# A change to a kernel

A Trainium2 kernel in raw Bass. Each change is traced through the code before it is run; then its result is given, and at the end why.

## The inputs

From the reference program:

~~~python
kernel_name = 'mk_conv_attn_hybrid_d2_conv_nchw256_r4_ddac19'
~~~

The reference program's inputs, by name, type and shape:

~~~text
x: float32 [4, 64, 56, 56]
L0_conv_w1c: float32 [32, 64]
L0_conv_b1c: float32 [32]
L0_conv_w2c: float32 [32, 64]
L0_conv_b2c: float32 [32]
L0_conv_w3c: float32 [64, 64]
L0_conv_b3c: float32 [64]
L0_conv_bn1_g: float32 [32]
L0_conv_bn1_b: float32 [32]
L0_conv_bn1_m: float32 [32]
L0_conv_bn1_v: float32 [32]
L0_conv_cw1: float32 [32, 32]
L0_conv_bn2_g: float32 [32]
L0_conv_bn2_b: float32 [32]
L0_conv_bn2_m: float32 [32]
L0_conv_bn2_v: float32 [32]
L0_conv_cw2: float32 [8, 32]
L0_conv_cw2_b: float32 [8]
L1_attn_att_w: float32 [192]
L1_attn_z_w: float32 [64, 128]
L1_attn_z_b: float32 [64]
L1_attn_r_w: float32 [64, 128]
L1_attn_r_b: float32 [64]
L1_attn_f_w: float32 [64, 128]
L1_attn_f_b: float32 [64]
L1_ffn_Wg: float32 [64, 8]
L1_ffn_bg: float32 [8]
L1_ffn_W1: float32 [8, 64, 256]
L1_ffn_b1: float32 [8, 256]
L1_ffn_W2: float32 [8, 256, 64]
L1_ffn_b2: float32 [8, 64]
~~~

## The kernel

This version passes the check below. Parts that the changes do not touch are left out, as marked.

~~~python
from contextlib import ExitStack
import numpy as np
import concourse.bass as bass
from concourse import mybir
F32 = mybir.dt.float32
F16 = mybir.dt.float16
ALU = mybir.AluOpType
ACT = mybir.ActivationFunctionType
AX = mybir.AxisListType
B, C, H, W = 4, 64, 56, 56
PIX = H * W
PAIRS = B // 2
# ... lines 13 to 18 left out
CH = ROWS * W
NCH = H // ROWS
# ... lines 21 to 25 left out
BANK = 512
# ... lines 27 to 30 left out
    at, out = 0, {}
# ... lines 32 to 42 left out
def conv_prepare(nc, x, consts, tok_c, cst, tok, x1, x2p, x3st, x3_dram, x3_sent):
    with ExitStack() as ctx:
        def sb(name, shape, dt=F32):
            return ctx.enter_context(nc.sbuf_tensor(name, shape, dt))
        def sem(name):
            return ctx.enter_context(nc.semaphore(name))
# ... lines 49 to 60 left out
        psx = ctx.enter_context(nc.psum_tensor("cp_psx", [128, 2, 4, BANK], F32))
# ... lines 62 to 80 left out
        def mat(name, i=0, n=128):
            a = CONV_COLS[name][0] + i * n
            return cst[:, a:a + n]
        with nc.Block() as block:
# ... lines 85 to 104 left out
            def _(v):
# ... lines 106 to 111 left out
                v.tensor_copy(half[:, 0:1], vec("mhalf"))
                v.tensor_copy(half[:, 1:2], vec("mhalf"))
                v.tensor_scalar(bnv[:, 0:1], vec("v1"), EPS, None, ALU.add)
                v.tensor_scalar(bnv[:, 1:2], vec("v2"), EPS, None, ALU.add).then_inc(var_ready, 1)
# ... lines 116 to 124 left out
                v.tensor_scalar(cwt[:, :], mat("cw1"), tmp[:, 1:2], None, ALU.mult).then_inc(bn_ready, 1)
                v.wait_ge(cw_turned, 1)
                v.tensor_copy(mat("cw1"), psx[:, 1, 0, 0:128]).then_inc(cw_copied, 1)
# ... lines 128 to 141 left out
                v.tensor_scalar(var[:, :], var[:, :], EPS, None, ALU.add).then_inc(var_ready, 1)
                v.wait_ge(rstd_ready, 2)
                for t in range(PAIRS):
                    v.tensor_scalar(xn[:, t, :], xin[:, t, :], gm[:, t, 0:1], rstd[:, t:t + 1],
                                    ALU.subtract, ALU.mult).then_inc(xn_ready, 1)
# ... lines 147 to 161 left out
            def _(act):
# ... lines 163 to 165 left out
                for k in range(NCH):
                    act.wait_ge(conv_done, k + 1)
                    ps = psx[:, k % 2, :, 0:CH]
# ... lines 169 to 179 left out
            def _(pe):
                pe.wait_ge(c_in, 16)
                pe.wait_ge(bn_ready, 1)
                pe.transpose(psx[:, 1, 0, 0:128], cwt[:, :], mat("ident")).then_inc(cw_turned, 1)
# ... lines 184 to 186 left out
                for k in range(NCH):
# ... lines 188 to 191 left out
                    for o, name, i in ((0, "w1", 0), (1, "w2", 0), (2, "w3", 0), (3, "w3", PAIRS)):
                        for t in range(PAIRS):
                            if k == 0 and o == 0:
                                pe.wait_ge(xn_ready, t + 1)
                            part = slice(64 * t, 64 * t + 64)
                            ins = pe.matmul(psx[part, k % 2, o, 0:CH], mat(name, i + t)[:, part],
                                            xn[:, t, k * CH:(k + 1) * CH], start=True, stop=True,
                                            tile_position=(0, 64 * t))
                    ins.then_inc(conv_done, 1)
def conv_main(nc, x, cst, front, win, x3_dram, x3_sent, conv_out, tres_in, last_in, early_added):
    with ExitStack() as ctx:
        def sb(name, shape, dt=F32):
            return ctx.enter_context(nc.sbuf_tensor(name, shape, dt))
        def psum(name, shape):
            return ctx.enter_context(nc.psum_tensor(name, shape, F32))
        def sem(name):
            return ctx.enter_context(nc.semaphore(name))
# ... lines 209 to 219 left out
        rden = sb("cm_rden", [128, CH])
# ... lines 221 to 254 left out
        def mat(name, n=128):
            a = CONV_COLS[name][0]
            return cst[:, a:a + n]
# ... lines 258 to 268 left out
        with nc.Block() as block:
# ... lines 270 to 302 left out
            def _(pool):
# ... lines 304 to 325 left out
                for t in range(PAIRS):
                    pool.wait_ge(tres_in[t], 32)
                    pool.tensor_tensor(tres[:, t, early], tres[:, t, early], xa[:, t, early],
                                       ALU.add).then_inc(early_added, 1)
            @block.vector
            def _(v):
                def running(s):
                    c, k = divmod(s, STEPS)
                    v.wait_ge(logit_out, s + 1)
                    if k == 0:
                        if c >= 2:
                            v.wait_ge(rot_done, 2 * (c - 1))
                        v.tensor_scalar(top[:, c % 2, :], ps_lg[:, 0:CH], lane_bias(s), None,
                                        ALU.add).then_inc(run_done, 1)
                    else:
                        v.wait_ge(run_done, s)
                        v.scalar_tensor_tensor(out=top[:, c % 2, :], in0=ps_lg[:, 0:CH], scalar=lane_bias(s),
                                               in1=top[:, c % 2, :], op0=ALU.add, op1=ALU.max).then_inc(run_done, 1)
# ... lines 344 to 349 left out
                def product(s, hs):
# ... lines 351 to 361 left out
                    v.tensor_tensor(prod[:, hs, :, 0:CH].rearrange("p s (r c) -> p s r c", c=W),
                                    ev.rearrange("p s (r c) -> p s r c", c=W), wv, ALU.mult).then_inc(prod_done, 1)
                v.memset(hid[96:128, 1, :, :], 0.0).then_inc(lanes_done, 1)
                v.memset(rden_d[:, :, :], 0.0).then_inc(lanes_done, 1)
                for T in TURNS:
                    c = chunk_at(T, MUL_D)
                    if c is not None:
                        v.wait_ge(wide_out, c + 1)
                        v.tensor_tensor(cout[:, :, :], cout[:, :, :],
                                        rden[:, :].unsqueeze(1).broadcast_to([128, 2, CH]),
                                        ALU.mult).then_inc(out_done, 1)
# ... lines 373 to 387 left out
            def _(act):
# ... lines 389 to 414 left out
                def sums_out(c):
# ... lines 416 to 420 left out
                def place(c):
# ... lines 422 to 426 left out
                    for q in range(NQ):
                        part = slice(32 * q, 32 * q + 32)
                        ins = act.copy(rden_d[part, q, :], rden_q[part, :, :].rearrange("p h n -> p (h n)"))
                    ins.then_inc(rden_placed, 1)
                def widened(c):
# ... lines 432 to 434 left out
                    act.copy(rden[:, :], ps_lg[:, 0:CH]).then_inc(wide_out, 1)
# ... lines 436 to 455 left out
            def _(pe):
                def hidden(s):
# ... lines 458 to 461 left out
                    for q in range(n):
                        for b in range(B):
                            rows = slice(32 * b, 32 * b + 32)
                            ins = pe.matmul(ps_hid[32 * q:32 * q + 32, b, 0:CH], mat("cw1")[rows, 32 * b:32 * b + 32],
                                            diff[rows, s % ND, q, :], start=True, stop=True,
                                            tile_position=(32 * b, 32 * q))
                    ins.then_inc(hid_done, 1)
                def logits(s):
                    c, k = divmod(s, STEPS)
# ... lines 471 to 477 left out
                    for b in range(B):
                        ins = pe.matmul(ps_lg[32 * b:32 * b + 32, 0:CH], mat("cw2", 32), hid[:, s % 2, b, :],
                                        start=True, stop=True, tile_position=(0, 32 * b))
                    ins.then_inc(logit_done, 1)
                def rotate(c, turn):
# ... lines 483 to 485 left out
                    pe.matmul(ps_lg[:, 0:CH], mat("rot1" if turn else "rot2"), top[:, c % 2, :], start=True,
                              stop=True).then_inc(rot_done, 1)
                def widen(c, T):
                    pe.wait_ge(run_done, min(N, T - 1))
                    pe.wait_ge(rden_placed, c + 1)
                    pe.matmul(ps_lg[:, 0:CH], mat("tap_sum_all"), rden_d[:, :, :].rearrange("p q n -> p (q n)"),
                              start=True, stop=True).then_inc(wide_done, 1)
                    pe.wait_ge(wide_out, c + 1)
                def sums(s, hs):
                    c, k = divmod(s, STEPS)
# ... lines 496 to 500 left out
                    for r in range(4):
                        ins = pe.matmul(ps_acc[32 * r:32 * r + 32, hs, 0:CH + EXT], mat("tap_in", 32),
                                        prod[:, hs, r, :], start=(k == 0), stop=(k == STEPS - 1),
                                        tile_position=(0, 32 * r))
# ... lines 505 to 522 left out
NT = -(-PIX // TT)
# ... lines 524 to 528 left out
EP = E // 2
BACK = 13
NORM = 112
TOK_COLS, TOK_N = columns([
    ("ident", 128), ("centre", 128), ("drop", 128), ("wx", 3 * 128), ("wa", 3 * C), ("den", 128), ("fold", C), ("tvec", 12)])
FFN_COLS, FFN_N = columns([
    ("w1", E * HID), ("w2", HT * C), ("b1", HT), ("b2", EP), ("wg", 2 * E), ("bg", 2 * E), ("rank", 2 * E),
    ("spread", 2 * EP * 128)])
TVEC = {n: i for i, n in enumerate(["keep", "one", "wa", "wb", "wc", "bz", "br", "bf"])}
# ... lines 538 to 541 left out
def columns_of(k):
    return slice(k * CH, (k + 1) * CH) if isinstance(k, int) else bass.ds(k * CH, CH)
# ... lines 544 to 547 left out
def attention(nc, tok, tres, xa, xhat, xT, xs, vh, vl, wa, attn, early_added, last_in, t1_dram, in_t, rden_dram):
    with ExitStack() as ctx:
        def sb(name, shape, dt=F32):
            return ctx.enter_context(nc.sbuf_tensor(name, shape, dt))
        def psum(name, shape):
            return ctx.enter_context(nc.psum_tensor(name, shape, F32))
        def sem(name):
            return ctx.enter_context(nc.semaphore(name))
# ... lines 556 to 570 left out
        rden = sb("at_rden", [128, CH])
        halves = sb("at_halves", [DP, 2, DN])
        den = sb("at_den", [DP, DN])
        var = sb("at_var", [128, PAIRS, 2 * NT])
        rstd = sb("at_rstd", [128, PAIRS, 2 * NT])
        mhalf = sb("at_mhalf", [128, 2 * NT])
        flat = attn[:, :, :].rearrange("p b n -> p (b n)")
# ... lines 578 to 583 stand in the diff
        SL = (NT + 1) // 2
        LAG = 2
        folded = sem("at_folded")
        added = sem("at_added")
        stored = [sem(f"at_stored{t}") for t in range(PAIRS)]
# ... lines 589 to 592 left out
        mhalf_set = sem("at_mhalf_set")
# ... lines 594 to 605 left out
        rough_done = sem("at_rough_done")
        rough_max = sem("at_rough_max")
        top_done = sem("at_top_done")
        top_turned = sem("at_top_turned")
# ... lines 610 to 615 stand in the diff
        sums_out = sem("at_sums_out")
        gathered = sem("at_gathered")
        den_summed = sem("at_den_summed")
        inverted = sem("at_inverted")
        rden_sent = sem("at_rden_sent")
        rden_in = sem("at_rden_in")
        prob_zero = sem("at_prob_zero")
        def mat(name, i=0, n=128):
            a = TOK_COLS[name][0] + i * n
            return tok[:, a:a + n]
# ... lines 626 to 642 left out
        def before(b, q, n):
            return (b - 1, NCH + q - n) if isinstance(q, int) and q < n else (b, q - n)
        def turn_bank(t, g):
            return ps_m[:, g % 2, :] if t == 0 else ps_s[:, 0, g % 2, :]
        def back_bank(t, g):
# ... lines 648 to 653 stand in the diff
            tiles = group_tiles(g)
            return slice(tiles[0] * TT, tiles[0] * TT + sum(tile_tokens(n) for n in tiles))
        def first_bank(k):
            return ps_s[:, k % 4 // 2, k % 2, 0:CH]
        with nc.Block() as block:
            @block.sync
            def _(sp):
# ... lines 661 to 664 left out
                def stack(t):
                    sp.wait_ge(stored[t], 16)
                    sp.wait_ge(split, NG + t)
                    for i in range(2):
                        part = slice(64 * i, 64 * i + 64)
                        sp.dma_start(xs[0:64, 2 * t + i, :], hi[t][part, :]).then_inc(spread[2 * t + i], 16)
                        sp.dma_start(xs[64:128, 2 * t + i, :], lo[t][part, :]).then_inc(spread[2 * t + i], 16)
                def maxima(b, q):
                    sp.wait_ge(top_half, q + (b * NCH + 1))
                    sp.dma_start(vh[127:128, b, columns_of(q)].rearrange("p (a t) -> p a t", t=NORM),
                                 mrow[:, :]).then_inc(top_in, 16)
                def denominators(m, k, n):
# ... lines 677 to 689 stand in the diff
                    if i >= 2:
                        denominators(*divmod(i - 2, NCH), i - 2)
                    maxima(*divmod(i, NCH))
                    if i == 0:
# ... lines 694 to 697 left out
                for i in range(B * NCH - 2, B * NCH):
                    denominators(*divmod(i, NCH), i)
                sp.wait_ge(top_in, 16 * B * NCH)
                sp.wait_ge(rden_in, 16 * B * NCH)
            @block.gpsimd
            def _(pool):
                pool.memset(mhalf[:, :], -0.5).then_inc(mhalf_set, 1)
                pool.wait_ge(mhalf_set, 1)
                for t in range(PAIRS):
                    for g in range(NG):
                        w = group_rows(g)
                        rows = slice(2 * GROUP * g, min(2 * NT, 2 * GROUP * (g + 1)))
# ... lines 710 to 715 stand in the diff
                    if g == 0:
                        pe.wait_ge(early_added, t + 1)
                    if g == (PIX - CH) // (GROUP * TT):
                        pe.wait_ge(added, t + 1)
                    if g >= 2:
                        pe.wait_ge(turned_out, t * NG + g - 1)
                    for n in group_tiles(g):
                        w = tile_tokens(n)
                        ins = pe.matmul(turn_bank(t, g)[0:w, (n % GROUP) * 128:(n % GROUP) * 128 + 128],
                                        tres[:, t, n * TT:n * TT + w], mat("centre"), start=True, stop=True)
                    ins.then_inc(turned, 1)
                def turn_back(t, g):
# ... lines 728 to 732 left out
                    for n in group_tiles(g):
                        w = tile_tokens(n)
                        ins = pe.transpose(back_bank(t, g)[:, (n % GROUP) * TT:(n % GROUP) * TT + w],
                                           xT[0:w, t, n, :], mat("ident")[0:w, 0:w])
                    ins.then_inc(back, 1)
                def project(b, k, bank):
                    pe.matmul(bank, proj[:, b % 2, :], xhat[:, b // 2, columns_of(k)],
                              start=True, stop=True).then_inc(v_done, 1)
                def rough_scores(b, q, i, par, e):
                    a, kb = divmod(e, NCH)
                    begin = b == 0 and isinstance(q, int) and q == 0
# ... lines 744 to 747 left out
                    elif e == PROJECT_BANK and not begin and before(b, q, 1)[0] in range(B - 1):
                        pe.wait_ge(vl_done, i + NCH)
                    start = q * CH + a * NORM
                    queries = slice(start, start + NORM) if isinstance(q, int) else bass.ds(start, NORM)
                    pe.matmul(ps_m[0:NORM, e % RB, 0:CH], vh[:, b, queries], xs[:, b, kb * CH:(kb + 1) * CH],
                              start=True, stop=True).then_inc(rough_done, 1)
                def scores(m, k, n, par, s, a):
                    if a == 0 and s < SL - 1 and not (isinstance(n, int) and n == 0 and s < 2):
# ... lines 756 to 758 left out
                    for h, half in enumerate((vh, vl)):
                        ins = pe.matmul(ps_s[0:w, (s + par) % 2, a, 0:CH], xs[:, m, t * TT:t * TT + w],
                                        half[:, m, columns_of(k)], start=(h == 0), stop=(h == 1))
                    if a == len(tiles(s)) - 1:
                        ins.then_inc(score_done, 1)
                def sums(m, n, s, a):
                    if a == 0:
                        if s == 0 and isinstance(n, int) and n == 0:
                            pe.wait_ge(prob_zero, 1)
                        elif s == 0:
                            pe.wait_ge(sums_out, n)
# ... lines 770 to 772 left out
                    ins = pe.matmul(ps_a[64 * a:64 * a + 64, 0:CH], xT[:, m // 2, t, 64 * i:64 * i + 64],
                                    prob_of(s)[:, a, :], start=(t < 2), stop=(t >= NT - 2), tile_position=(0, 64 * a))
                    if a == len(tiles(s)) - 1:
                        ins.then_inc(sum_done, 1)
                pe.matmul(ps_s[:, 0, 0, 0:3 * C], mat("drop"), mat("wa", 0, 3 * C), start=True, stop=True)
                pe.matmul(ps_s[:, 0, 1, 0:1], mat("drop"), vec("wb"), start=True, stop=True).then_inc(folded, 1)
# ... lines 779 to 790 left out
                def body(b, q, i, par):
                    step = (b, q) if isinstance(q, int) else None
                    m, k = before(b, q, 1)
                    late = before(b, q, 2)[0]
                    attend = step != (0, 0)
                    if step == (0, 1):
                        pe.wait_ge(back_out, PAIRS * NG)
                    if b < B and isinstance(q, int) and q == 0:
                        pe.wait_ge(spread[b], 32)
                    for s in range(SL):
# ... lines 801 to 805 left out
                        elif attend and s == 1 and step != (0, 1):
# ... lines 807 to 809 left out
                        if rough:
                            rough_scores(b, q, i, par, rough[0])
                        for a in range(2):
                            if attend and a < len(tiles(s)):
                                if s == 0 and a == 0:
                                    pe.wait_ge(top_in, i * 16)
                                scores(m, k, i - 1, 1 - par, s, a)
                            if a + 1 < len(rough):
                                rough_scores(b, q, i, par, rough[a + 1])
# ... lines 819 to 825 left out
                        if s == TURN_AT and b < B:
                            pe.wait_ge(top_done, i + 1)
                            pe.transpose(ps_m[0:QT, TURN_BANK, 0:NORM], mtop[:, :],
                                         mat("ident")[0:NORM, 0:NORM]).then_inc(top_turned, 1)
# ... lines 830 to 837 left out
            def _(act):
# ... lines 839 to 842 left out
                def body(b, q, i, par):
                    step = (b, q) if isinstance(q, int) else None
                    if step == (0, 1):
                        act.wait_ge(ready, 2)
                    for s in range(SL):
                        if step != (0, 0):
# ... lines 849 to 858 left out
                            act.activation(prob_of(s)[0:w, 0:a, :], ps_s[0:w, (s + 1 - par) % 2, 0:a, 0:CH],
# ... lines 860 to 867 left out
                    if step == (0, 0):
                        first_half(1)
                def turn_out(t, g):
                    tiles = group_tiles(g)
                    w = group_rows(g)
                    here = slice(tiles[0], tiles[-1] + 1)
# ... lines 874 to 880 left out
                def turn_back_out(t, g):
# ... lines 882 to 884 left out
                    act.copy(xhat[:, t, at], bank).then_inc(back_out, 1)
# ... lines 886 to 888 left out
                def first_half(t):
                    act.wait_ge(back_out, (t + 1) * NG)
                    act.activation(hi[t], xhat[:, t, :], ACT.Identity, bias=vec("one"),
# ... lines 892 to 902 left out
            def _(v):
# ... lines 904 to 908 left out
                def query_rest(b, k, u, bank):
                    v.wait_ge(vh_done, u + 1)
                    v.scalar_tensor_tensor(out=vl[:, b, columns_of(k)], in0=bank, scalar=vbias[:, :],
                                           in1=vh[:, b, columns_of(k)], op0=ALU.add,
                                           op1=ALU.subtract).then_inc(vl_done, 1)
                def rows(g):
                    return slice(2 * GROUP * g, min(2 * NT, 2 * GROUP * (g + 1)))
# ... lines 916 to 918 left out
                def add(t):
                    late = slice(PIX - CH, PIX)
                    v.wait_ge(last_in[t], 16)
                    v.tensor_tensor(tres[:, t, late], tres[:, t, late], xa[:, t, late], ALU.add).then_inc(added, 1)
                def variance(t, g):
                    w = group_rows(g)
                    v.wait_ge(turned_out, t * NG + g + 1)
                    link(v.tensor_reduce(var[0:w, t, rows(g)], by_row(sq, g), AX.X, ALU.add))
                    v.tensor_scalar(var[0:w, t, rows(g)], var[0:w, t, rows(g)], 1.0 / C, EPS, ALU.mult,
                                    ALU.add).then_inc(var_done, 1)
                def normalize(t, g):
                    at = by_row(xT[:, t, :, :], g)
                    v.wait_ge(rstd_done, t * NG + g + 1)
                    v.tensor_tensor(at, at, rstd[0:group_rows(g), t, rows(g)].unsqueeze(2).broadcast_to(list(at.shape)),
                                    ALU.mult).then_inc(normed, 1)
                def lower(g):
                    at = group_columns(g)
                    v.wait_ge(hi_done, g + 1)
                    v.scalar_tensor_tensor(out=lo[0][:, at], in0=back_bank(0, g)[:, 0:at.stop - at.start],
                                           scalar=vec("keep"), in1=hi[0][:, at], op0=ALU.mult,
                                           op1=ALU.subtract).then_inc(split, 1)
                def second_half(t):
                    v.wait_ge(hi_done, NG + t)
                    v.scalar_tensor_tensor(out=lo[t], in0=xhat[:, t, :], scalar=vec("keep"), in1=hi[t],
                                           op0=ALU.mult, op1=ALU.subtract).then_inc(split, 1)
                def ones(t):
                    v.wait_ge(back, (t + 1) * NG)
                    for c in (C - 1, 2 * C - 1):
# ... lines 947 to 953 left out
                for i in range(2):
                    part = slice(64 * i, 64 * i + 64)
                    for d in range(2):
                        ins = v.tensor_scalar(proj[part, i, 64 * d:64 * d + 64], mat("drop")[part, 0:64],
                                              vec("wc")[part], None, ALU.mult)
                link(ins)
                for i in range(2):
                    part = slice(64 * i, 64 * i + 64)
                    v.tensor_copy(proj[part, i, 63:64], vec("wa")[part])
                v.wait_ge(folded, 1)
                v.tensor_copy(wa[:, :], ps_s[:, 0, 0, 0:3 * C])
                v.tensor_copy(vbias[:, :], ps_s[:, 0, 1, 0:1]).then_inc(ready, 1)
                for t in range(PAIRS):
                    add(t)
# ... lines 968 to 970 left out
                    if 1 <= g <= NG:
                        normalize(0, g - 1)
                    if g >= 3:
                        lower(g - 3)
# ... lines 975 to 992 stand in the diff
                        if b < B:
                            v.wait_ge(rough_done, i * RO + e + 1)
                            v.tensor_reduce(mpart[:, e // NCH, e % NCH:e % NCH + 1], ps_m[0:NORM, e % RB, 0:CH],
                                            AX.X, ALU.max).then_inc(rough_max, 1)
                        if step == (0, 0) and e % PER_SLOT == PER_SLOT - 1:
                            if e // PER_SLOT < NG:
                                variance(1, e // PER_SLOT)
# ... lines 1000 to 1006 stand in the diff
                            invert(i - 2)
                    if step == (0, 0):
                        ones(1).then_inc(ready, 1)
                    if b < B:
                        v.wait_ge(rough_max, i * RO + RO)
                        v.tensor_reduce(mtop[:, :], mpart[:, :, :], AX.X, ALU.max).then_inc(top_done, 1)
                        v.wait_ge(top_turned, i + 1)
                        if step != (0, 0):
                            v.wait_ge(top_in, i * 16)
# ... lines 1016 to 1028 stand in the diff
            return ctx.enter_context(nc.sbuf_tensor(name, shape, dt))
        def sem(name):
            return ctx.enter_context(nc.semaphore(name))
        R = NT * 2
        NHB = 8
        NB = PAIRS * NCH
# ... lines 1035 to 1045 left out
        mhalf = sb("ge_mhalf", [128, R])
# ... lines 1047 to 1052 left out
        part = sb("ge_part", [128, EP, CH])
        total = sb("ge_total", [128, 2, CH])
        spread16 = sb("ge_spread16", [128, 2 * EP * 128], F16)
        ps = ctx.enter_context(nc.psum_tensor("ge_ps", [128, 8, BANK], F32))
        g3 = hid[:, 0:6, :].rearrange("p (g j) n -> p g j n", j=3)
        own = [attn[:, 2 * t:2 * t + 2, :].rearrange("p b n -> p (b n)") for t in range(PAIRS)]
# ... lines 1059 to 1062 left out
        ps_o, ps_w, ps_t, ps_n = ps[:, 2:4], ps[:, 4], ps[:, 5], ps[:, 6:8]
        def narrow(b, k):
            return b == 0 and k < WIDE_AT
        def hidden_banks(b, k):
            return (0, 1) if narrow(b, k) else (0, 1, 6, 7)
        def hidden_bank(b, k, j):
            return hidden_banks(b, k)[j % len(hidden_banks(b, k))]
        def back_bank(t, g):
# ... lines 1071 to 1076 stand in the diff
        wt_zero = sem("ge_wt_zero")
        cast = sem("ge_cast")
        w1l_done = sem("ge_w1l_done")
        turned = sem("ge_turned")
        turned_out = sem("ge_turned_out")
# ... lines 1082 to 1106 left out
        def mat(name, i=0, n=128):
            cols, tile = (FFN_COLS, ffn) if name in FFN_COLS else (TOK_COLS, tok)
            a = cols[name][0] + i * n
            return tile[:, a:a + n]
# ... lines 1111 to 1115 left out
        def rows_of(g):
            return slice(2 * GROUP * g, min(R, 2 * GROUP * (g + 1)))
# ... lines 1118 to 1131 left out
        with nc.Block() as block:
            @block.sync
            def _(sp):
                sp.dma_start(ffn[:, :], ffn_c).then_inc(ffn_in, 16)
                sp.dma_start(tres[:, 1, :], t1_dram[1]).then_inc(in_t[1], 16)
                for t in range(PAIRS):
                    sp.wait_ge(split, t + 1)
                    for i in range(2):
                        part_i = slice(64 * i, 64 * i + 64)
                        sp.dma_start(own16[t][0:64, i, :], hi[t][part_i, :]).then_inc(stacked[t], 16)
                        sp.dma_start(own16[t][64:128, i, :], lo[t][part_i, :]).then_inc(stacked[t], 16)
                def body(b, k, u, before):
                    sp.wait_ge(res_done, u + 1)
                    i = b % 2
                    sp.dma_start(bass.AP(tensor=out.tensor, offset=b * C * PIX + k * CH, ap=[[PIX, C], [1, CH]]),
                                 tres[64 * i:64 * i + 64, b // 2, columns_of(k)]).then_inc(sent, 16)
                units(sp, body)
# ... lines 1149 to 1165 stand in the diff
                    pe.wait_ge(used, t * NCH + min(NCH, -(-(at + n) // CH)))
                    if g >= 2:
                        pe.wait_ge(turned_out, t * NG + g - 1)
                    elif t > 0:
                        pe.wait_ge(w_out, t * NG)
                    for n in group_tiles(g):
                        w = tile_tokens(n)
                        ins = pe.matmul(ps_n[0:w, g % 2, (n % GROUP) * 128:(n % GROUP) * 128 + 128],
                                        tres[:, t, n * TT:n * TT + w], mat("centre"), start=True, stop=True)
                    ins.then_inc(turned, 1)
                def turn_back(t, g):
# ... lines 1177 to 1179 left out
                    for n in group_tiles(g):
                        w = tile_tokens(n)
                        ins = pe.transpose(back_bank(t, g)[:, (n % GROUP) * TT:(n % GROUP) * TT + w],
                                           xT[0:w, t, n, :], mat("ident")[0:w, 0:w])
                    ins.then_inc(back, 1)
                def logits(t):
                    pe.wait_ge(back_out, (t + 1) * NG)
                    for n in range(NT):
                        w = tile_tokens(n)
                        ins = pe.matmul(ps_n[0:w, 1, 16 * n:16 * n + 16], xhat[:, t, n * TT:n * TT + w],
                                        mat("wg", 0, 2 * E), start=True, stop=True)
                    ins.then_inc(logits_done, 1)
                def turn_weights(t, g):
# ... lines 1193 to 1195 left out
                    for n in group_tiles(g):
                        w = tile_tokens(n)
                        ins = pe.transpose(ps_n[0:16, g % 2, n % GROUP * TT:n % GROUP * TT + w],
                                           lg[0:w, 2 * n:2 * n + 2, :].rearrange("p r e -> p (r e)"),
# ... lines 1200 to 1207 stand in the diff
                        turn_back(0, i - BACK_D)
                    if i == BACK_D + NG:
                        pe.wait_ge(ffn_in, 16)
                        logits(0)
# ... lines 1212 to 1224 left out
                def outer(j, u, before):
                    ep = j // HP2
                    n, a, h = order(ep)[j % HP2]
                    if j % HP2 == 0 and (before or ep >= 2):
                        pe.wait_ge(part_done, u * EP + ep - 1)
                    pe.wait_ge(gelu_done, u * HT + j + 1)
                    ins = pe.matmul(ps_o[64 * a:64 * a + 64, ep % 2, 0:CH], mat("w2", n, C), hid[:, j % NHB, :],
                                    start=(h == 0), stop=(h == 1), tile_position=(0, 64 * a))
                    if j % HP2 == HP2 - 1:
                        ins.then_inc(o_done, 1)
                def weights(b, k, u, ep):
                    if ep >= 1 or not (isinstance(u, int) and u == 0):
                        pe.wait_ge(wide_out, u * EP + ep)
                    s = (b % 2) * EP + ep
                    pe.matmul(ps_w[:, 0:CH], spread16[:, s * 128:(s + 1) * 128], wt[:, b // 2, columns_of(k)],
                              start=True, stop=True).then_inc(wide_done, 1)
                def body(b, k, u, before):
                    def hidden(j):
# ... lines 1243 to 1246 left out
                        if before or j >= behind:
                            pe.wait_ge(gelu_done, u * HT + j - behind + 1)
                        for h, w in enumerate((w1h, w1l)):
                            ins = pe.matmul(ps[:, hidden_bank(b, k, j), 0:CH], w[:, n * 128:(n + 1) * 128],
                                            own16[b // 2][:, b % 2, columns_of(k)], start=(h == 0), stop=(h == 1))
                        ins.then_inc(h_done, 1)
                    if b % 2 == 0 and isinstance(k, int) and k == 0:
# ... lines 1254 to 1257 left out
                    for first in range(0, HT, size):
# ... lines 1259 to 1263 left out
                        elif first == 0 and before:
                            weights(*before, u - 1, EP - 1)
                        for j in group:
                            if j >= HP2:
                                outer(j - HP2, u, before)
                            elif before:
                                outer(HT - HP2 + j, u - 1, True)
                        if HP2 + 2 in group and before:
                            fold(before[0], u - 1)
# ... lines 1273 to 1275 left out
                def fold(b, u):
                    i = b % 2
                    pe.wait_ge(sum_done, u * 3 + 3)
                    pe.matmul(ps_t[64 * i:64 * i + 64, 0:CH], mat("fold", 0, C), total[:, 1, :], start=True,
                              stop=True, tile_position=(0, 64 * i)).then_inc(total_done, 1)
                pe.wait_ge(cast, 2)
                pe.wait_ge(w1l_done, 1)
                pe.wait_ge(tanh_done, 3 * NB)
# ... lines 1284 to 1289 left out
            def _(act):
                def tanh(t, k, j):
# ... lines 1292 to 1295 left out
                    act.activation(g3[:, g % 2, j, :], ps[:, (3 * g + j) % 4, 0:CH], ACT.Tanh,
                                   bias=vec("bz") if j == 0 else hb[:, j - 1:j],
                                   scale=1.0 if j == 0 else 0.5).then_inc(tanh_done, 1)
                def turn_out(t, g):
                    tiles = group_tiles(g)
                    w = group_rows(g)
                    here = slice(tiles[0], tiles[-1] + 1)
# ... lines 1303 to 1307 left out
                def turn_back_out(t, g):
                    at, n = tokens_of(g)
                    act.wait_ge(back, t * NG + g + 1)
                    act.copy(xhat[:, t, at:at + n], back_bank(t, g)[:, 0:n]).then_inc(back_out, 1)
                def first_half(t):
                    act.wait_ge(back_out, (t + 1) * NG)
                    act.copy(hi[t], xhat[:, t, :]).then_inc(hi_done, 1)
# ... lines 1315 to 1322 left out
                for i in range(NB):
# ... lines 1324 to 1329 left out
                    if i == 3:
                        act.wait_ge(ffn_in, 16)
                        act.copy(w1h[:, :], mat("w1", 0, E * HID)).then_inc(cast, 1)
                    if i == 4:
                        act.copy(spread16[:, :], mat("spread", 0, 2 * EP * 128)).then_inc(cast, 1)
# ... lines 1335 to 1353 left out
                def body(b, k, u, before):
                    for j in range(HT):
# ... lines 1356 to 1359 left out
                        act.activation(hid[:, j % NHB, :], ps[:, hidden_bank(b, k, j), 0:CH], ACT.Gelu,
                                       bias=mat("b1", n, 1)).then_inc(gelu_done, 1)
                        if narrow(b, k):
                            aside(k, j)
                act.wait_ge(used, NB)
                units(act, body)
            @block.vector
            def _(v):
# ... lines 1368 to 1372 left out
                def residual_of_gates(t, k):
# ... lines 1374 to 1381 left out
                    v.scalar_tensor_tensor(out=tres[:, t, at], in0=r, scalar=0.5, in1=tres[:, t, at],
                                           op0=ALU.mult, op1=ALU.add).then_inc(used, 1)
# ... lines 1384 to 1386 left out
                def variance(t, g):
# ... lines 1388 to 1390 left out
                    v.tensor_scalar(var[0:w, rows_of(g)], var[0:w, rows_of(g)], 1.0 / C, EPS, ALU.mult,
                                    ALU.add).then_inc(var_done, 1)
                def normalize(t, g):
                    at = by_row(xT[:, t, :, :], g)
                    v.wait_ge(rstd_done, t * NG + g + 1)
                    v.tensor_tensor(at, at, rstd[0:group_rows(g), rows_of(g)].unsqueeze(2).broadcast_to(list(at.shape)),
                                    ALU.mult).then_inc(normed, 1)
                def second_half(t):
                    v.wait_ge(hi_done, t + 1)
                    v.tensor_tensor(lo[t], xhat[:, t, :], hi[t], ALU.subtract).then_inc(split, 1)
# ... lines 1401 to 1425 left out
                def weights(t):
# ... lines 1427 to 1432 left out
                    v.tensor_tensor(lg[:, :, :], one1[:, :, :], eq[:, :, :], ALU.add).then_inc(w_done, 1)
# ... lines 1434 to 1441 left out
                for i in range(NB):
# ... lines 1443 to 1447 left out
                    if i == 5:
                        v.wait_ge(cast, 1)
                        v.tensor_tensor(w1l[:, :], mat("w1", 0, E * HID), w1h[:, :], ALU.subtract).then_inc(w1l_done, 1)
# ... lines 1451 to 1481 left out
                def body(b, k, u, before):
                    for ep in range(EP):
# ... lines 1484 to 1493 left out
                        v.scalar_tensor_tensor(out=part[:, ep, :], in0=ps_o[:, ep % 2, 0:CH], scalar=mat("b2", ep, 1),
                                               in1=wide[:, :], op0=ALU.add,
                                               op1=ALU.mult).then_inc(part_done, 1)
                        if b == 0:
                            aside(k, ep)
                def residual(b, k, u):
# ... lines 1500 to 1502 left out
                    v.tensor_tensor(at, at, ps_t[64 * i:64 * i + 64, 0:CH], ALU.add).then_inc(res_done, 1)
# ... lines 1504 to 1506 left out
            def _(pool):
# ... lines 1508 to 1512 left out
                pool.memset(mhalf[:, :], -0.5).then_inc(wt_zero, 1)
# ... lines 1514 to 1519 left out
                pool.tensor_tensor(lo[0], xhat[:, 0, :], hi[0], ALU.subtract).then_inc(split, 1)
                def body(b, k, u, before):
# ... lines 1522 to 1524 left out
                    pool.tensor_tensor(total[:, 0, :], part[:, 0, :], part[:, 1, :], ALU.add).then_inc(sum_done, 1)
# ... lines 1526 to 1530 left out
                    pool.tensor_tensor(total[:, 0, :], total[:, 0, :], part[:, 2, :], ALU.add).then_inc(sum_done, 1)
# ... lines 1532 to 1538 left out
                    pool.tensor_tensor(total[:, 1, :], total[:, 0, :], part[:, 3, :], ALU.add).then_inc(sum_done, 1)
# ... lines 1540 to 1543 left out
def token_constants(w):
# ... lines 1545 to 1549 left out
        at = cols[name][0] + i * a.shape[1]
# ... lines 1551 to 1586 left out
    v[:, TVEC["one"]] = np.tile(np.arange(C) == C - 1, 2)
    a = w["L1_attn_att_w"]
    v[:, TVEC["wa"]] = np.tile(a[:C], 2)
# ... lines 1590 to 1595 left out
def build(nc, x, conv_c, tok_c, ffn_c, out):
# ... lines 1597 to 1600 left out
    with ExitStack() as whole:
        def sb(name, shape):
            return whole.enter_context(nc.sbuf_tensor(name, shape, F32))
        def sems(name, n):
            return [whole.enter_context(nc.semaphore(f"{name}{i}")) for i in range(n)]
# ... lines 1606 to 1608 left out
        wa = sb("wa", [128, 3 * C])
# ... lines 1610 to 1615 left out
        with nc.sbuf_tensor("cst", [128, CONV_N], F32) as cst:
# ... lines 1617 to 1622 left out
        xhat = second_window(win)
        with nc.sbuf_tensor("attn", [128, B, PIX], F32) as attn:
            with nc.sbuf_tensor("vh", [128, B, PIX], F16) as vh, nc.sbuf_tensor("vl", [128, B, PIX], F16) as vl:
# ... lines 1626 to 1633 left out
        at = CONV_COLS[name][0] + i * a.shape[1]
# ... lines 1635 to 1690 left out
~~~

## The check

Each version is built for the chip and then run in the instruction-level simulator with its race detector on. The run must end, and the outputs must be finite and agree with the reference within bounds. A version can fail by a data race, a semaphore race, a deadlock, NaN or inf, wrong values, a read of memory that it has not written, or a refusal by the build. The simulator fills memory that was never written with NaN and refuses most reads of bytes that still belong to an earlier tile. The race detector takes semaphore waits and drains, with what follows from them, as order. Queue order serves between TensorE's matmuls and transposes, except in the row-tile case below; on another engine it does not order a compute instruction's write after an earlier compute instruction's read, whatever the distance. It also counts as data races, when nothing orders them, two engines on one PSUM bank and 32-partition quadrant, reads included; two matmuls from different row tiles of one tiling mode into one bank and quadrant; and two Pool instructions in which different Q7 cores both read or both write the same 16 partitions, the cores being counted from each operand's start partition. A wait on an engine's compute instruction covers its earlier compute instructions. Most reads of SBUF or PSUM bytes last written under another tensor's name are refused, padding included.

## Change 1, to the kernel above

~~~diff
--- before.py
+++ after.py
@@ -578,6 +578,8 @@
         sq = flat[:, 0:NT * 128].rearrange("p (n c) -> p n c", c=128)
         hi = [attn[:, B - PAIRS + t, :].bitcast(F16)[:, 0:PIX] for t in range(PAIRS)]
         lo = [attn[:, B - PAIRS + t, :].bitcast(F16)[:, PIX:2 * PIX] for t in range(PAIRS)]
+        stage = flat[:, 0:2 * CH].rearrange("p (a n) -> p a n", a=2)
+        moved_half = flat[:, 2 * CH:4 * CH].rearrange("p (a n) -> p a n", a=2)
         ps_s = psum("at_ps_s", [128, 2, 2, BANK])
         ps_m = psum("at_ps_m", [128, RB, BANK])
         ps_a = psum("at_ps_a", [128, BANK])
@@ -610,6 +612,8 @@
         top_half = sem("at_top_half")
         top_in = sem("at_top_in")
         divided = sem("at_divided")
+        half_in = sem("at_half_in")
+        halves_added = sem("at_halves_added")
         score_done = sem("at_score_done")
         exp_done = sem("at_exp_done")
         sum_done = sem("at_sum_done")
@@ -648,6 +652,8 @@
             if t == 0:
                 return ps_a if g % 2 else ps_m[:, RB - 1, :]
             return ps_s[:, 1, g % 2, :]
+        def sum_rows(m):
+            return slice(64, 128) if m % 2 == 0 else slice(0, 64)
         def group_rows(g):
             return tile_tokens(group_tiles(g)[-1])
         def group_columns(g):
@@ -677,13 +683,15 @@
                     sp.wait_ge(sums_out, n + 1)
                     for a in range(2):
                         sp.dma_start(halves[:, a, :],
-                                     attn[64 * a + C - 1:64 * a + C, m, columns_of(k)]
+                                     stage[64 * a + C - 1:64 * a + C, n % 2, :]
                                      .rearrange("p (a n) -> p a n", n=DN)).then_inc(gathered, 16)
+                    sp.dma_start(moved_half[sum_rows(m), n % 2, :],
+                                 stage[sum_rows(m + 1), n % 2, :]).then_inc(half_in, 16)
                     sp.wait_ge(inverted, n + 1)
                     sp.dma_start(rden_dram.rearrange("o (a n) -> (o a) n", n=DN), den[:, :]).then_inc(rden_sent, 16)
                     sp.wait_ge(rden_sent, (n + 1) * 16)
-                    if not (isinstance(n, int) and n == 0):
-                        sp.wait_ge(divided, n)
+                    if n > 0:
+                        sp.wait_ge(divided, n + 2)
                     sp.dma_start(rden[:, :], rden_dram.broadcast_to([128, CH])).then_inc(rden_in, 16)
                 stack(0)
                 for i in range(B * NCH):
@@ -710,6 +718,19 @@
                         pool.wait_ge(var_done, t * NG + g + 1)
                         pool.tensor_tensor(rstd[0:w, t, rows], var[0:w, t, rows], mhalf[0:w, rows],
                                            ALU.pow).then_inc(rstd_done, 1)
+                def finish(m, k, n, par):
+                    at = attn[sum_rows(m), 2 * (m // 2) + 1, columns_of(k)]
+                    pool.wait_ge(divided, n + 2)
+                    pool.wait_ge(half_in, (n + 1) * 16)
+                    pool.tensor_tensor(at, stage[sum_rows(m), par, :], moved_half[sum_rows(m), par, :],
+                                       ALU.add).then_inc(halves_added, 1)
+                    pool.wait_ge(rden_in, (n + 1) * 16)
+                    pool.wait_ge(halves_added, n + 1)
+                    pool.tensor_tensor(at, at, rden[sum_rows(m), :], ALU.mult).then_inc(divided, 1)
+                pool.memset(mhalf[:, 0:1], -0.5).then_inc(divided, 1)
+                pool.memset(mhalf[:, 1:2], -0.5).then_inc(divided, 1)
+                for n in range(B * NCH):
+                    finish(*divmod(n, NCH), n, n % 2)
             @block.tensor
             def _(pe):
                 def turn(t, g):
@@ -975,18 +996,15 @@
                 for k in range(NCH):
                     query_rest(0, k, k, first_bank(k))
                 ones(0)
-                def block_out(m, k, n):
+                def block_out(n, par):
                     v.wait_ge(sum_done, n * SL + SL)
-                    v.tensor_copy(attn[:, m, columns_of(k)], ps_a[:, 0:CH]).then_inc(sums_out, 1)
+                    v.wait_ge(divided, n + 1)
+                    v.tensor_copy(stage[:, par, :], ps_a[:, 0:CH]).then_inc(sums_out, 1)
                 def invert(n):
                     v.wait_ge(gathered, (n + 1) * 32)
                     v.tensor_tensor(den[:, :], halves[:, 0, :], halves[:, 1, :], ALU.add).then_inc(den_summed, 1)
                     v.wait_ge(den_summed, n + 1)
                     v.reciprocal(den[:, :], den[:, :]).then_inc(inverted, 1)
-                def multiply(m, k, n):
-                    v.wait_ge(rden_in, (n + 1) * 16)
-                    v.tensor_tensor(attn[:, m, columns_of(k)], attn[:, m, columns_of(k)], rden[:, :],
-                                    ALU.mult).then_inc(divided, 1)
                 def body(b, q, i, par):
                     step = (b, q) if isinstance(q, int) else None
                     for e in range(RO):
@@ -1000,7 +1018,7 @@
                             if 1 <= e // PER_SLOT <= NG:
                                 normalize(1, e // PER_SLOT - 1)
                         if e == PER_SLOT * LAG and step not in ((0, 0), (0, 1)):
-                            block_out(*before(b, q, 2), i - 2)
+                            block_out(i - 2, par)
                         if e == RO // 2 and step == (0, 1):
                             second_half(1)
                         if e == RO // 2 and step not in ((0, 0), (0, 1)):
@@ -1016,13 +1034,10 @@
                         v.tensor_copy(mrow[:, :], ps_m[0:QT, TURN_BANK, 0:NORM]).then_inc(top_half, 1)
                     if b < B - 1:
                         query_rest(b + 1, q, i + NCH, ps_m[:, PROJECT_BANK, 0:CH])
-                    if step not in ((0, 0), (0, 1)):
-                        multiply(*before(b, q, 2), i - 2)
                 steps(v, body)
-                last = (B - 1, NCH - 1, B * NCH - 1)
-                block_out(*last)
-                invert(last[2])
-                multiply(*last)
+                last = B * NCH - 1
+                block_out(last, last % 2)
+                invert(last)
 def gates_and_experts(nc, tok, ffn_c, wa, xhat, xT, attn, tres, in_t, t1_dram, out):
     with ExitStack() as ctx:
         def sb(name, shape, dt=F32):
@@ -1071,6 +1086,7 @@
             return ps[:, 4 + g % 2] if t == 0 else ps_n[:, g % 2]
         ffn_in = sem("ge_ffn_in")
         gate_done = sem("ge_gate_done")
+        input_done = sem("ge_input_done")
         tanh_done = sem("ge_tanh_done")
         used = sem("ge_used")
         dve = sem("ge_dve")
@@ -1149,17 +1165,25 @@
                 sp.wait_ge(sent, 16 * UNITS)
             @block.tensor
             def _(pe):
-                def gate(t, k, j):
-                    n = (t * NCH + k) * 3 + j
-                    at = columns_of(k)
+                def gate_input(n):
+                    (t, k), j = divmod(n // 3, NCH), n % 3
                     if n >= 4:
                         pe.wait_ge(tanh_done, n - 3)
                     for i in range(2):
-                        pe.matmul(ps[64 * i:64 * i + 64, n % 4, 0:CH], mat("wx", 2 * j + i, C), xhat[:, t, at],
-                                  start=True, stop=False, tile_position=(0, 64 * i))
+                        part = slice(64 * i, 64 * i + 64)
+                        ins = pe.matmul(ps[part, n % 4, 0:CH], mat("wx", 2 * j + i, C)[part, :],
+                                        xhat[part, t, columns_of(k)], start=True, stop=False,
+                                        tile_position=(64 * i, 64 * i))
+                    ins.then_inc(input_done, 1)
+                def gate_sums(n):
+                    (t, k), j = divmod(n // 3, NCH), n % 3
+                    pe.wait_ge(input_done, n + 1)
                     for i in range(2):
-                        ins = pe.matmul(ps[64 * i:64 * i + 64, n % 4, 0:CH], wa[:, j * C:(j + 1) * C],
-                                        attn[:, 2 * t + i, at], start=False, stop=True, tile_position=(0, 64 * i))
+                        part = slice(64 * i, 64 * i + 64)
+                        other = slice(64 - 64 * i, 128 - 64 * i)
+                        ins = pe.matmul(ps[part, n % 4, 0:CH], wa[other, j * C:(j + 1) * C],
+                                        attn[other, 2 * t + 1, columns_of(k)], start=False, stop=True,
+                                        tile_position=(64 - 64 * i, 64 * i))
                     ins.then_inc(gate_done, 1)
                 def turn(t, g):
                     at, n = tokens_of(g)
@@ -1200,8 +1224,12 @@
                                            mat("ident")[0:w, 0:w])
                     ins.then_inc(w_turned, 1)
                 for i in range(NB):
-                    for j in range(3):
-                        gate(*divmod(i, NCH), j)
+                    for n in range(3 * i, 3 * i + 3):
+                        gate_input(n)
+                        if n >= 1:
+                            gate_sums(n - 1)
+                    if i == NB - 1:
+                        gate_sums(3 * NB - 1)
                     if 0 <= i - TURN_D < NG:
                         turn(0, i - TURN_D)
                     if 0 <= i - BACK_D < NG:
~~~

### Trace

1. The hunks, in order.
   - `stage` and `moved_half`: views of `flat` (attn) columns 0:2CH and 2CH:4CH, two slots each.
   - Semaphores `half_in` and `halves_added`.
   - `sum_rows(m)`: 64:128 for even m, 0:64 for odd m.
   - SP: gathers read `stage`; a third DMA fills `moved_half` and adds 16 to `half_in`; the `divided` wait becomes n + 2 for n > 0.
   - Pool: two memsets of `mhalf` columns that add to `divided`, then `finish` for each of B * NCH chunks, writing attn slots 1 and 3.
   - DVE: `block_out` copies ps_a into `stage` after `divided` n + 1; `multiply` is removed.
   - Gates: `input_done`; `gate` splits into `gate_input` and `gate_sums`, row tiles of 64, the sums one n behind.

2. Who else owns the bytes of `stage` and `moved_half`? `sq` is `flat[:, 0:NT * 128]`, so it overlaps them. `variance(1, g)` reads it on DVE during step (0, 0). `block_out(0)` runs at step (0, 2). Pool's pow for (1, g) waits `var_done`, and `normalize(1, g)` waits `rstd_done` on DVE, so by the last normalize every variance read has finished before DVE goes on. The `moved_half` DMA waits `sums_out`, which covers DVE's earlier work. `hi`/`lo` lie in slots 2 and 3; slot 3 is written by `finish` only from m = 2, long after `stack(1)`. The old code rewrote the same slots. No new overlap appears.

3. Arithmetic of the halves. For m = 0, `moved_half[64:128]` receives `stage[0:64]` (sum_rows(1)), and `finish` adds `stage[64:128]` into attn rows 64:128, slot 1. For m = 1 it lands in rows 0:64, slot 1. `gate_sums` with i = 0 reads `other` = 64:128 of slot 2t + 1, and i = 1 reads 0:64. These match. The old contraction over 128 rows of `wa` added both halves, so each half of `wa` carries the full weights. Row C-1 of each half is still gathered from `stage`. The values agree.

4. Do the memsets of `mhalf` columns 0 and 1 overwrite reads still in flight on Pool? Only the pows with g = 0 read those columns (rows(0)). `normalize(1, 0)` on DVE waits the rstd of (1, 0), and DVE's later `variance(1, 2)` gives the `var_done` that Pool waits for pow (1, 2). That orders both g = 0 pows before the memsets. The first memset of the block is covered by `mhalf_set`. Closed.

5. Pool's cores. `finish(0)` starts at partition 64, the pows and memsets at 0, so different cores serve partitions 64:80. `pool.wait_ge(divided, n + 2)` with n = 0 needs both memsets, which covers all earlier Pool work. `halves_added` n + 1 separates add from multiply. `divided` is 3 after chunk 0, and `finish(1)` waits 3; the change of start partition at each new m is ordered too. All operands are in SBUF, start at 0 or 64, and Pool may use them.

6. `stage` reuse. `block_out(n)` waits `divided` n + 1. For n = 2 that is 3, reached by `finish(0)`, which itself waited `half_in` 16 and `rden_in` 16; the latter follows `inverted` and so `gathered`. The slot's three readers are done. For the last chunk the same count holds. `den` and `halves` keep their old chain. `rden` for chunk n waits `divided` n + 2, that is `finish(n - 1)`; n = 0 has no earlier reader.

7. Does `half_in` count the right DMA? Pool waits `pool.wait_ge(half_in, (n + 1) * 16)`. One DMA per chunk adds 16, all onto one semaphore. The question is whether the DMA of chunk n + 1 can be issued before that of chunk n has landed.
   - SP, chunk 1: issues the `moved_half` DMA, waits `inverted` 2, `rden_sent` 32, `divided` 3 (= `finish(0)`), issues the `rden` DMA.
   - SP, chunk 2: waits `sums_out` 3, then issues its `moved_half` DMA.
   - `sums_out` 3 is `block_out(2)`, which waited `divided` 3: `finish(0)` again, whose wait was `half_in` 16.
   - `inverted` 2 stands on `gathered` 64, the two other DMAs of chunk 1, not on `half_in`.
   
   So nothing before the chunk 2 issue waits for `half_in` 32 or for `finish(1)`. The DMAs of chunks 1 and 2 can be in flight together.

8. Does queue order on SP save it? The Trainium skill's page "DMA: Bandwidth & Descriptors" says that completion is not FIFO per issuing engine, and that when two DMAs in flight share a semaphore, early engine completions of the second can fill the count of the first. `finish(1)` waits 32, which can be met by 16 of chunk 0 plus a mix of chunks 1 and 2. Its increments are not ordered with the wait. The neighbours show the contrast: `rden_in` of n is issued only after `finish(n - 1)` waited n * 16; `gathered` is closed by `inverted`; `rden_sent` is waited by SP itself. `half_in` alone lacks such a link. The same arises for chunk 0 and 1: before chunk 1's issue, SP waited `inverted` 1 and `sums_out` 2, and `block_out(1)` waits `divided` 2, met by the memsets. The first occurrence is therefore at n = 0.

9. Memory of the double slot: DMA n + 2 into the slot of `finish(n)` needs `sums_out` n + 3, which waited `divided` n + 3, so `finish(n)` has read it. Only the count is open.

10. Gates. `gate_input` i = 0 uses tile (0, 0) into partitions 0:64, `gate_sums` i = 0 tile (64, 0) into the same bank and quadrants: different row tiles. `pe.wait_ge(input_done, n + 1)` closes it. Bank reuse: `gate_input(n)` waits `tanh_done` n - 3. At n = 4 that is tanh 0, after sums 0. `start=True` clears only its own quadrants. The rows of `wx` outside `part` are assumed zero; those lines are left out.

11. The lag. At the end of trip i, for i < NB - 1, the sums reach n = 3i + 1, so chunk i is completed only in trip i + 1, while `turn` in trip i waits `used`. Whether TURN_D leaves room is left out; nothing printed shows a cycle.

12. Weighing. The one fault met on printed lines is `half_in`: consecutive DMAs share it with no wait between them, so the wait in `finish` can be met by different increments, already at the first chunks. It stands in the order itself, not in timing. The gate lag is only a possibility. The forecast is a semaphore race.

Verdict before the run: it fails with a semaphore race (chance of passing: 14 in 100).

### Result

The version passed the check.

## Why change 1 passed

A near version failed with a data race:

~~~text
RaceCondition: Serialization hazard (Pool instruction with Q7 core 4 writing SBUF partitions 64-79 then Pool instruction with Q7 core 0 writing SBUF partitions 64-79): the earlier instruction is Pool instruction #222 and engine Pool is only synchronized with Pool instructions through #221 when the current instruction issues; two Q7 cores both reading, or both writing, the same 16 SBUF partitions at the same time can corrupt data and hang the Pool engine (seen on trn2 hardware). Make the Pool engine wait for the earlier instruction's completion before it issues the current one.
Earlier instruction:
[cut]
~~~

From that version to this one:

~~~diff
--- before.py
+++ after.py
@@ -721,4 +721,5 @@
                 def finish(m, k, n, par):
                     at = attn[sum_rows(m), 2 * (m // 2) + 1, columns_of(k)]
+                    pool.wait_ge(divided, n + 2)
                     pool.wait_ge(half_in, (n + 1) * 16)
                     pool.tensor_tensor(at, stage[sum_rows(m), par, :], moved_half[sum_rows(m), par, :],
~~~

The change could most easily have broken at the first `finish`, where Pool instructions that start at partition 0 meet one that starts at 64.

`pool.memset(mhalf[:, 1:2], -0.5)` starts at partition 0, so core 4 writes partitions 64-79. The add of `finish(0)` starts at 64, so core 0 writes 64-79. The rule comes from the check and the message: Pool must wait for the earlier completion. `pool.wait_ge(divided, n + 2)` does: at n = 0 it needs 2, one from each memset.

The near version lacks only that line. Its message, synchronized "through #221" but not #222, fits: `half_in` follows `sums_out`, and `block_out(0)` waited `divided` 1, the first memset. #222 is thus likely the second memset.

Within a chunk `halves_added` separates add from multiply. Later, the same line covers the previous multiply. For `gate_sums`, which uses other row tiles than `gate_input` in one bank, `pe.wait_ge(input_done, n + 1)` gives the order.

No printed wait on `half_in` itself separates successive `half_in` DMAs. The checker evidently accepted them, and the run does not show why.

The trace in hindsight. Step 8 went wrong: "`half_in` alone lacks such a link", made a certain fault in step 12. The count in step 7 is right: chunk n + 1 is issued after `finish(n - 1)`, not `finish(n)`. What was assumed is that only a wait on `half_in` could help. The last sentence of step 7, that the DMAs of chunks 1 and 2 can be in flight together, rests on the same assumption and was not shown.

Step 8 set aside `rden_sent` as "waited by SP itself". Yet that DMA is issued after the half DMA on the same SP row, and SP waits `(n + 1) * 16` before going on. The Trainium skill's DMA page says a semaphore increment lands only after every earlier write from that SDMA engine. If the `den` store uses all engines of the half DMA, its completion implies that the half DMA has landed. `DP`, which decides this, is not printed, so the chip question stays open and the simulator pass does not settle it.

Step 5 did find the line that separates the two runs.

To carry over. When Pool instructions with different start partitions follow each other, check for a completion wait between them. Before calling a shared DMA semaphore a certain race, also check whether a later DMA from the same queue, on the same SDMA engines, is waited on in full before the next one.
